# A change to a kernel

A Trainium2 kernel in raw Bass. Each change is traced through the code before it is run; then its result is given, and at the end why.

## The inputs

From the reference program:

~~~python
kernel_name = 'mk_decoder_preln_d2_seqx_r8_1da5e3'
~~~

The reference program's inputs, by name, type and shape:

~~~text
x: float32 [32, 64, 256]
ctx_2048: float32 [32, 64, 256]
L0_attn_wq_codes: float32 [256, 2048]
L0_attn_wq_scales: float32 [8, 2048]
L0_attn_bq: float32 [2048]
L0_attn_wk_codes: float32 [256, 2048]
L0_attn_wk_scales: float32 [8, 2048]
L0_attn_bk: float32 [2048]
L0_attn_wv_codes: float32 [256, 2048]
L0_attn_wv_scales: float32 [8, 2048]
L0_attn_bv: float32 [2048]
L0_attn_wo_codes: float32 [2048, 256]
L0_attn_wo_scales: float32 [64, 256]
L0_attn_bo: float32 [256]
L0_xattn_wq: float32 [256, 2048]
L0_xattn_wk: float32 [256, 512]
L0_xattn_wv: float32 [256, 512]
L0_xattn_wo: float32 [2048, 256]
L0_xattn_wk_ctx: float32 [256, 512]
L0_xattn_wv_ctx: float32 [256, 512]
L0_xattn_q_norm_w: float32 [128]
L0_xattn_k_norm_w: float32 [128]
L0_ffn_w_gate: float32 [256, 1024]
L0_ffn_w_up: float32 [256, 1024]
L0_ffn_w_down: float32 [1024, 256]
L1_attn_Wq: float32 [256, 256]
L1_attn_Wk: float32 [256, 64]
L1_attn_Wv: float32 [256, 64]
L1_attn_Wo: float32 [256, 256]
L1_ffn_gate_weight: float32 [32, 256]
L1_ffn_gate_up_proj: float32 [32, 192, 256]
L1_ffn_down_proj: float32 [32, 256, 96]
L1_ffn_similarity: float32 [32, 32]
~~~

## The kernel

This version passes the check below. Parts that the changes do not touch are left out, as marked.

~~~python
import numpy as np
from contextlib import ExitStack, contextmanager
import concourse.bass as bass
from concourse import mybir
F32 = mybir.dt.float32
F16 = mybir.dt.float16
I32 = mybir.dt.int32
BF16 = mybir.dt.bfloat16
ALU = mybir.AluOpType
ACT = mybir.ActivationFunctionType
AX = mybir.AxisListType
P = 128
B, S, D = 32, 64, 256
TOKENS = B * S
KD = D // P
TILES = TOKENS // P
SUBS = 4
STEPS = TILES // SUBS
TOK = SUBS * P
# ... lines 20 to 22 left out
        self.sem = core.sem(name)
        self.per = per
    def at(self, i, k):
        return i * self.per + (self.per + k)
# ... lines 27 to 52 left out
        self.nc, self.ctx, self.ins, self.out = nc, ctx, ins, out
        self.sems = []
        self.arena = ctx.enter_context(nc.sbuf_tensor("arena", [P, 205 * KB // 4], F32))
        self.ps = ctx.enter_context(nc.psum_tensor("ps", [P, 8, 512], F32))
# ... lines 57 to 59 left out
        self.ident = base.take([P, P], F32)
# ... lines 61 to 69 left out
    def sem(self, name):
        handle = self.nc.alloc_semaphore(name)
        self.sems.append(handle)
        return handle
# ... lines 74 to 84 left out
    for j, (src, hi, lo) in enumerate(jobs, first):
# ... lines 86 to 90 left out
    for j, (src, hi, lo) in enumerate(jobs, first):
        raw = core.staging[0:src.shape[0], j % 2, 0:src.shape[1]]
# ... lines 93 to 133 left out
def credit(eng, *tallies):
    for t in tallies:
        eng.sem_inc(t.sem, t.per)
# ... lines 137 to 139 left out
        last = nc.tensor.matmul(out, a, b, start=start and n == 0, stop=stop and n == len(pairs) - 1,
                                skip_group_check=not group)
# ... lines 142 to 169 left out
def attn_stage(core, w, jobs=(), first=0):
    nc, ps = core.nc, core.ps
    RING, SC, T, O, A = (0, 1), 2, 3, (4, 5), (6, 7)
    region = Region(core, AT_ATTN)
    sb = lambda shape, dt=F32: region.take(shape, dt)
    bias, bo = sb([P, 3, ATTN_HEADS]), sb([P, D])
    xT = [sb([P, STEPS, KD, TOK], F16) for p in range(2)]
    xnorm = sb([P, SUBS, D])
    codes, scales = (sb([P, ATTN_RAWS, CHUNK]) for _ in range(2))
    qT, kT = (sb([P, 2, TOK]) for _ in range(2))
    v = [sb([P, 2, SUBS, ATTN_GROUP * ATTN_HD], F16) for p in range(2)]
    top, total, inv = (sb([P, 2, SUBS]) for _ in range(3))
    shift, e, prob = (sb([P, 2, SUBS, S]) for _ in range(3))
# ... lines 183 to 188 left out
    sem = lambda name: core.sem("attn_" + name)
# ... lines 190 to 192 left out
    s_made = sem("made")
    s_normed, s_turned, s_hi, s_lo, s_biased = (sem(c) for c in ("normed", "x_turned", "x_hi", "x_lo", "biased"))
    q_ready, k_ready, v_ready, q_kept, k_kept, v_hi, v_lo = (sem(c) for c in ("q_ready", "k_ready", "v_ready", "q_kept", "k_kept", "v_hi", "v_lo"))
    scored, maxed, shifted, exped, summed, inverse, probs = (sem(c) for c in ("scored", "maxed", "shifted", "exped", "summed", "inverse", "probs"))
    turned, pT_hi, pT_lo, mixed, o_hi, o_lo, projected, added = (sem(c) for c in ("probs_turned", "pT_hi", "pT_lo", "mixed", "o_hi", "o_lo", "projected", "added"))
    s_stats, s_meaned = sem("stats"), sem("meaned")
    raw = w.raw(core)
# ... lines 200 to 211 left out
    with nc.Block() as block:
# ... lines 213 to 448 left out
        def _(pool):
            def make(j):
                src, sc, dst = raw[j]
# ... lines 452 to 475 left out
CROSS_HEADS, CROSS_KVH, CROSS_HD = 16, 4, 128
CROSS_REP = CROSS_HEADS // CROSS_KVH
CROSS_GW = CROSS_REP * CROSS_HD
CROSS_SCALE = 1.0 / float(np.sqrt(CROSS_HD))
# ... lines 480 to 485 stand in the diff
    def __init__(self, region):
        self.q = [region.take([P, KD, CROSS_HEADS * CROSS_HD], F16) for p in range(2)]
        self.kv = [region.take([P, 4, KD, CROSS_KVH * CROSS_HD], F16) for p in range(2)]
        self.out = [region.take([P, CROSS_HEADS, D], F16) for p in range(2)]
    def jobs(self, core):
# ... lines 491 to 496 left out
        for t in range(CROSS_HEADS):
            out += chunks(core.ins["L0_xattn_wo"][t * P:(t + 1) * P, :], [q[:, t, :] for q in self.out])
# ... lines 499 to 505 stand in the diff
    x_hi = tally("x_hi", SUBS)
# ... lines 507 to 513 stand in the diff
    roped = tally("roped", SUBS * CROSS_TURNS)
    joined = tally("joined", SUBS * CROSS_TURNS)
    scaled = tally("scaled", SUBS * CROSS_TURNS)
    turned, turn_kept = tally("turned", SUBS * CROSS_TURNS), tally("turn_kept", SUBS * CROSS_TURNS)
    scored = tally("scored", CROSS_UNITS)
    maxed, shifted, totalled, inverse = (tally(c, CROSS_UNITS) for c in ("maxed", "shifted", "totalled", "inverse"))
    exped = tally("exped", CROSS_UNITS)
    probs = tally("probs", CROSS_UNITS)
    p_turned, pT_kept = tally("p_turned", CROSS_UNITS), tally("pT_kept", CROSS_UNITS)
    mixed, o_hi, o_lo = tally("mixed", CROSS_UNITS), tally("o_hi", CROSS_UNITS), tally("o_lo", CROSS_UNITS)
    projected = tally("projected", CROSS_UNITS)
# ... lines 525 to 531 stand in the diff
            return region.take(shape, dt)
        xT = [sb(f"xT{p}", [P, 2, KD, P], F16) for p in range(2)]
# ... lines 534 to 546 stand in the diff
        shift, prob = (sb(c, [P, 2, 4, CROSS_KEYS], F32) for c in ("shift", "prob"))
        e = shift
        pT = sb("pT", [P, 2, 2, CROSS_REP * S], F32)
# ... lines 550 to 561 stand in the diff
        @block.sync
        def _(sp):
            for n, name in enumerate(("cos", "sin", "L0_xattn_q_norm_w", "L0_xattn_k_norm_w")):
                sp.dma_start(raw[:, n, :], core.ins[name]).then_inc(s_const, 16)
            sp.dma_start(maskf[:, :], core.ins["mask"]).then_inc(s_const, 16)
            stage_weights(core, sp, jobs, first)
# ... lines 568 to 581 stand in the diff
                        src = cT if g % 2 == 0 else xT
# ... lines 583 to 594 stand in the diff
                    k, s, g = unit(t, L_SCORE)
                    if alive(k):
# ... lines 597 to 603 stand in the diff
                                last = nc.tensor.matmul(ps[:, SC, c * CROSS_KEYS:(c + 1) * CROSS_KEYS], qT[:, k % 2, b, r * P:(r + 1) * P],
                                                        kT[:, s % 2, g, b, :], start=False, stop=True, skip_group_check=True)
                        last.then_inc(scored.sem, 1)
# ... lines 607 to 615 left out
                    if alive(k):
                        pe.wait_ge(probs.sem, probs.at(i, k + 1))
                        pe.wait_ge(pT_kept.sem, pT_kept.at(i, k))
                        for c in range(4):
                            last = nc.tensor.transpose(ps[:, PT, c * P:(c + 1) * P], prob[:, k % 2, c, :], core.ident[:, :])
                        last.then_inc(p_turned.sem, 1)
# ... lines 622 to 633 stand in the diff
                        if g == 0:
                            pe.wait_ge(added.sem, added.at(i, s))
                        for r in range(CROSS_REP):
                            last = product(nc, ps[:, ACC, 0:D], [q[:, k % 2, r, :] for q in oT], [q[:, g * CROSS_REP + r, :] for q in w.out],
                                           g == 0 and r == 0, g == CROSS_KVH - 1 and r == CROSS_REP - 1)
                        last.then_inc(projected.sem, 1)
# ... lines 640 to 689 stand in the diff
                        act.wait_ge(projected.sem, projected.at(i, k - 1))
                        nc.scalar.activation(oT[0][:, k % 2].rearrange("p r (b q) -> p b r q", b=2),
                                             ps[:, O, :].rearrange("p (b r q) -> p b r q", b=2, r=CROSS_REP), ACT.Copy).then_inc(o_hi.sem, 1)
                    k, s, g = unit(t, L_PTURN)
                    if alive(k):
                        act.wait_ge(p_turned.sem, p_turned.at(i, k + 1))
                        act.wait_ge(mixed.sem, mixed.at(i, k - 1))
# ... lines 697 to 714 stand in the diff
            settle(core, dve, "x")
            credit(dve, xn, x_lo, summed, rooted, roped, maxed, shifted, totalled, inverse, o_lo, added)
            half = CROSS_HD // 2
            def make_tables():
                dve.wait_ge(s_const, 80)
# ... lines 720 to 728 stand in the diff
                for t in range(CROSS_UNITS):
                    k, s, g = unit(t, 0)
                    if alive(k) and g == 0:
                        dve.wait_ge(xn_turned.sem, xn_turned.at(i, s - 1))
# ... lines 733 to 754 stand in the diff
                        sc = ps[:, SC, :].rearrange("p (c m) -> p c m", c=4)
                        dve.wait_ge(scored.sem, scored.at(i, k + 1))
                        nc.vector.tensor_reduce(top[:, k % 2, :], sc, AX.X, ALU.max).then_inc(maxed.sem, 1)
# ... lines 758 to 768 stand in the diff
                            dve.wait_ge(squared.sem, squared.at(i, CROSS_TURNS * s + n + 1))
                            if n == 0:
                                dve.wait_ge(rooted.sem, rooted.at(i, RSQRT_STEPS * (s - 1)))
                            nc.vector.tensor_reduce(sums[:, s % 2, row * CROSS_KVH:(row + 1) * CROSS_KVH],
                                                    square[:, n % 2, :].rearrange("p (r d) -> p r d", d=CROSS_HD), AX.X, ALU.add).then_inc(summed.sem, 1)
# ... lines 774 to 799 left out
        def _(pool):
# ... lines 801 to 805 left out
            load_context(1)
# ... lines 807 to 832 stand in the diff
                        src = cRaw[:, s % 2]
                        pool.wait_ge(s_ctx[s % 2], 16 * (tile // 2 + 1))
                        pool.wait_ge(kv_ready.sem, kv_ready.at(i, CROSS_KVH * (s - 1)))
                        pool.sem_inc(core.passed, 1)
# ... lines 837 to 855 left out
        self.down = [region.take([P, FFN_FFT, D], F16) for p in range(2)]
# ... lines 857 to 864 left out
def ffn_stage(core, w, jobs=(), first=0):
    nc, ps = core.nc, core.ps
    G, U, ACC, R = (0, 1), (2, 3), (4, 5), 6
    region = Region(core, AT_FFN)
    sb = lambda shape, dt=F32: region.take(shape, dt)
    xnorm = sb([P, SUBS, D])
    xT = [sb([P, 2, KD, TOK], F16) for p in range(2)]
# ... lines 872 to 878 left out
    sem = lambda name: core.sem("ffn_" + name)
    s_settled, s_normed, s_turned, s_xhi, s_xlo = (sem(c) for c in ("stats", "normed", "turned", "xhi", "xlo"))
    s_gate, s_up, s_silu, s_h, s_mag = (sem(c) for c in ("gate", "up", "silu", "h", "mag"))
    s_beats, s_votes, s_kept, s_hi, s_lo, s_down, s_added = (sem(c) for c in ("beats", "votes", "kept", "hi", "lo", "down", "added"))
    BEATS, VOTES = 4, 7
    with nc.Block() as block:
# ... lines 885 to 909 left out
        def _(dve):
            settle(core, dve, "ffn")
            dve.drain().then_inc(s_settled, 1)
            def x_lo(j, c):
# ... lines 914 to 1042 left out
CH_CH = 4
CH_SETS, CH_RGS, CH_HALF = 8, 4, 4
# ... lines 1045 to 1051 left out
CH_SCALE = 0.5
AT_CHANNEL_K = (26 * KB, 42 * KB)
class ChannelKeys:
    def __init__(self, core):
        self.rows = Region(core, AT_CHANNEL_K).take([P, CH_RING, CH_SETS, D], F16)
        self.split = core.nc.dram_tensor("ch_keys", (TILES, CH_HEADS, CH_KEYROWS, D), F16, kind="Internal").ap()
    def store(self, sp, tile, hi, lo, sem):
        for r, part in enumerate((hi, hi, lo)):
            sp.dma_start(self.split[tile, :, r * CH_CH:(r + 1) * CH_CH, :], part).then_inc(sem, 16)
# ... lines 1061 to 1065 left out
def channel_stage(core, keys):
    nc, ps = core.nc, core.ps
    A, T, O = (0, 2), (4, 5, 6), 7
    kp = keys.rows
    region = Region(core, (AT_CHANNEL_K[1], AT_CHANNEL[1]))
    sb = lambda shape, dt=F32: region.take(shape, dt)
    qp = sb([P, CH_RING, CH_SETS, D], F16)
    xnorm = sb([P, D])
# ... lines 1074 to 1084 left out
    sem = lambda name: core.sem("ch_" + name)
    pair = lambda name: [sem(name + "0"), sem(name + "1")]
    q_in, k_in, v_in, m_in, o_out, o_in, t_in, i_out = (pair(c) for c in ("q_in", "k_in", "v_in", "m_in", "o_out", "o_in", "t_in", "i_out"))
    s_norm, s_hi, s_lo, s_vset, s_ones, s_zero = (sem(c) for c in ("norm", "hi", "lo", "vset", "ones", "zero"))
    s_scored, s_maxed, s_scoredT, s_exped, s_mixed, s_okept = (sem(c) for c in ("scored", "maxed", "scoredT", "exped", "mixed", "okept"))
# ... lines 1090 to 1333 left out
ALIBI_PAIRS = 2
ALIBI_UNITS = SUBS * ALIBI_PAIRS
# ... lines 1336 to 1349 left out
def alibi_stage(core, w, keys):
    nc, ps = core.nc, core.ps
    LNB, QB, KB_, VB, SC, PT, O, ACC = range(8)
    tally = lambda name, per: Tally(core, "al_" + name, per)
    normed, x_lo = tally("normed", SUBS), tally("x_lo", SUBS)
    xn_turned, x_hi = tally("xn_turned", SUBS), tally("x_hi", SUBS)
    q_ready, k_ready, v_ready = (tally(c, SUBS) for c in ("q_ready", "k_ready", "v_ready"))
    q_kept, k_kept, v_kept = (tally(c, SUBS) for c in ("q_kept", "k_kept", "v_kept"))
    scored = tally("scored", ALIBI_UNITS)
    biased, maxed, shifted, totalled, inverse = (tally(c, ALIBI_UNITS) for c in ("biased", "maxed", "shifted", "totalled", "inverse"))
    exped, probs = tally("exped", ALIBI_UNITS), tally("probs", ALIBI_UNITS)
    p_turned, pT_kept = tally("p_turned", ALIBI_UNITS), tally("pT_kept", ALIBI_UNITS)
    mixed, o_hi, o_lo = tally("mixed", ALIBI_UNITS), tally("o_hi", ALIBI_UNITS), tally("o_lo", ALIBI_UNITS)
    projected, added = tally("projected", SUBS), tally("added", SUBS)
    s_const, s_zero = core.sem("al_const"), core.sem("al_zero")
# ... lines 1365 to 1367 left out
    L_TURN, L_PROJ, L_SCORE, L_PROB, L_PTURN, L_MIX, L_OUT = 1, 2, 4, 5, 7, 7, 8
    region = Region(core, AT_FFN)
    sb = lambda name, shape, dt: region.take(shape, dt)
    xT = [sb(f"xT{p}", [P, 2, KD, P], F16) for p in range(2)]
    xnorm = sb("xnorm", [P, 2, D], F32)
    qT = sb("qT", [P, 2, ALIBI_PAIRS, P], F32)
    kT = sb("kT", [P, 2, 2, 8, S], F32)
# ... lines 1375 to 1382 left out
    def unit(t, lag):
        k = t - lag
        return k, k // ALIBI_PAIRS, k % ALIBI_PAIRS
# ... lines 1386 to 1584 left out
MOE_EXPERTS, MOE_TOPK, MOE_PRIMARY, MOE_FF = 32, 8, 4, 96
MOE_SECOND = MOE_TOPK - MOE_PRIMARY
# ... lines 1587 to 1595 stand in the diff
        self.down = [region.take([P, MOE_UNITS, D], F16) for p in range(2)]
    def jobs(self, core):
# ... lines 1598 to 1600 left out
        src = core.ins["L1_ffn_down_proj"].rearrange("f u d -> f (u d)")
        out += chunks(src, [q.rearrange("f u d -> f (u d)") for q in self.down])
        return out
def moe_schedule():
    backs, done = [], 0
# ... lines 1606 to 1611 left out
    backs.append([])
# ... lines 1613 to 1619 stand in the diff
    xT = [sb([P, 2, KD, TOK], F16) for p in range(2)]
# ... lines 1621 to 1623 left out
    s4 = sb([P, SUBS])
# ... lines 1625 to 1638 left out
    rest = sb([P, SUBS * MOE_SECOND])
# ... lines 1640 to 1647 stand in the diff
    sem = lambda name: core.sem("moe_" + name)
# ... lines 1649 to 1657 stand in the diff
        for j in range(STEPS):
            first = (-3, MOE_ROUTE_FIRST)[j] if j < 2 else (j - 1) * MOE_UNITS + MOE_ROUTE_AT
# ... lines 1660 to 1662 left out
    with nc.Block() as block:
        @block.sync
# ... lines 1665 to 1679 stand in the diff
            def route(j, t):
                if t in (1, 2):
# ... lines 1682 to 1688 stand in the diff
                if t == 4:
# ... lines 1690 to 1706 left out
                if t == 14:
# ... lines 1708 to 1710 left out
                    last.then_inc(s_cwturned, 1)
            def project(n, off, bank, ready):
                j, ee = n // MOE_UNITS, n % MOE_UNITS
                col = ee * 2 * P + off
# ... lines 1715 to 1726 stand in the diff
                if ee == 0:
                    pe.wait_ge(s_added, SUBS * j)
# ... lines 1729 to 1734 left out
            for n in range(MOE_ALL + 3):
# ... lines 1736 to 1738 left out
                if n < MOE_ALL:
                    if n % MOE_UNITS == 0:
                        pe.wait_ge(s_xlo, KD * (n // MOE_UNITS + 1))
# ... lines 1742 to 1755 stand in the diff
                if n >= 1:
                    for b in backs[n - 1]:
                        down(b)
        @block.scalar
        def _(act):
            def x_hi(j, c):
# ... lines 1762 to 1765 left out
            def route(j, t):
                if t in (1, 2):
                    x_hi(j, t - 1)
                if t == 5:
                    act.wait_ge(s_route, MOE_R_ALL * j + MOE_R_SHIFT)
                    nc.scalar.activation(pr, pr, ACT.Exp).then_inc(s_rexp, 1)
                if t == 8:
                    act.wait_ge(s_sec, j + 1)
# ... lines 1774 to 1782 stand in the diff
                    act.wait_ge(s_down, b - 3)
                nc.scalar.activation(hT[0][:, b % 4, :], h[:, b % MOE_HELD, :], ACT.Copy).then_inc(s_hi, 1)
# ... lines 1785 to 1801 left out
        def _(dve):
# ... lines 1803 to 1805 left out
            def step(instruction):
                nonlocal done
                done += 1
# ... lines 1809 to 1815 stand in the diff
                nc.vector.tensor_scalar(unit_diag, core.ident, -1.0, 1.0, ALU.mult, ALU.add).then_inc(s_setup, 1)
                dve.wait_ge(s_setup, 4)
                nc.vector.tensor_tensor(simdiag, simdiag, unit_diag, ALU.mult).then_inc(s_setup, 1)
# ... lines 1819 to 1866 left out
            def route(j, t):
# ... lines 1868 to 1894 left out
                    router_combine()
# ... lines 1896 to 1904 stand in the diff
                if n >= MOE_HELD:
                    dve.wait_ge(s_hi, n - MOE_HELD + 1)
                    dve.wait_ge(s_lo, n - MOE_HELD + 1)
                nc.vector.tensor_tensor(h[:, n % MOE_HELD, :], ps[:, U[n % 2], :], silu[:, n % 2, :], ALU.mult).then_inc(s_gated, 1)
# ... lines 1909 to 1916 stand in the diff
            def add(j):
                dve.wait_ge(s_down, MOE_UNITS * (j + 1))
# ... lines 1919 to 1938 left out
def build(nc, ins, out):
    with ExitStack() as ctx:
        core = Core(nc, ctx, ins, out)
# ... lines 1942 to 1948 left out
        first = [sum(len(j) for j in later[:n]) for n in range(3)]
# ... lines 1950 to 1961 left out
def constants():
    half = CROSS_HD // 2
# ... lines 1964 to 1966 left out
    sine = np.sin(angle)
# ... lines 1968 to 1981 stand in the diff
        "headmask": f32(row[:, None] // ALIBI_HD == np.arange(8)[None]),
        "cos": f32(np.tile(np.cos(angle), (2, 1))),
        "sin": f32(np.tile(sine, (2, 1))),
# ... lines 1985 to 1991 stand in the diff
    from concourse.bass_utils import run_bass_kernel_spmd
# ... lines 1993 to 2014 left out
    ins = {name: nc.dram_tensor(f"in_{name}", arrays[f"in_{name}"].shape, mybir.dt.from_np(arrays[f"in_{name}"].dtype),
                                kind="ExternalInput").ap() for name in a}
# ... lines 2017 to 2020 left out
~~~

## The check

Each version is built for the chip and then run in the instruction-level simulator with its race detector on. The run must end, and the outputs must be finite and agree with the reference within bounds. A version can fail by a data race, a semaphore race, a deadlock, NaN or inf, wrong values, a read of memory that it has not written, or a refusal by the build. The simulator fills memory that was never written with NaN and refuses most reads of bytes that still belong to an earlier tile.

## Change 1, to the kernel above

~~~diff
--- before.py
+++ after.py
@@ -480,6 +480,7 @@
 CROSS_RMS_EPS = 1e-6
 CROSS_UNITS = SUBS * CROSS_KVH
 CROSS_TURNS = 2 + CROSS_KVH
+CROSS_RING = 2 * CROSS_TURNS
 CROSS_NORMS = 2 * CROSS_KVH + CROSS_HEADS
 CROSS_KEYS = 2 * S
 class CrossWeights:
@@ -499,7 +500,8 @@
         return out
 def cross_stage(core, w, jobs=(), first=0):
     nc, ps = core.nc, core.ps
-    QP, KVP, TQ, SC, PT, O, ACC, LNB = range(8)
+    QP, KVP, SC, PT, O, ACC = range(6)
+    TQ = (6, 7)
     tally = lambda name, per: Tally(core, "x_" + name, per)
     xn = tally("xn", SUBS)
     xn_turned = tally("xn_turned", SUBS)
@@ -507,7 +509,7 @@
     x_lo = tally("x_lo", SUBS)
     c_hi, c_lo = tally("c_hi", SUBS), tally("c_lo", SUBS)
     kv_ready, q_ready = tally("kv_ready", CROSS_UNITS), tally("q_ready", CROSS_UNITS)
-    kv_kept, q_kept = tally("kv_kept", CROSS_UNITS), tally("q_kept", CROSS_UNITS)
+    v_kept = tally("v_kept", 2 * SUBS)
     squared = tally("squared", SUBS * CROSS_TURNS)
     summed = tally("summed", SUBS * CROSS_TURNS)
     rooted = tally("rooted", SUBS * RSQRT_STEPS)
@@ -525,7 +527,7 @@
     added = tally("added", SUBS)
     s_ctx = [core.sem("x_ctx0"), core.sem("x_ctx1")]
     s_const, s_tables = core.sem("x_const"), core.sem("x_tables")
-    L_TURN, L_PROJ, L_ROPE, L_FLIP, L_SCORE, L_PROB, L_PTURN, L_MIX, L_OUT = 1, 4, 8, 9, 11, 12, 13, 14, 15
+    L_TURN, L_PROJ, L_SCALE, L_FLIP, L_SCORE, L_PROB, L_PTURN, L_MIX, L_OUT = 2, 4, 8, 9, 11, 12, 13, 14, 15
     region = Region(core, AT_CROSS)
     with ExitStack() as own:
         def sb(name, shape, dt):
@@ -534,13 +536,11 @@
         cT = [sb(f"cT{p}", [P, 2, KD, P], F16) for p in range(2)]
         xnorm = sb("xnorm", [P, 2, D], F32)
         root = sb("root", [P, 3, CROSS_NORMS], F32)
-        qs = sb("qs", [P, 2, CROSS_KVH, CROSS_GW], F32)
-        ks = sb("ks", [P, 2, CROSS_KVH * CROSS_HD], F32)
         cRaw = sb("cRaw", [P, 2, KD, P], F32)
         v = sb("v", [P, SUBS, 2, CROSS_KVH * CROSS_HD], F32)
         square = sb("square", [P, 2, CROSS_GW], F32)
         sums, rms = sb("sums", [P, 2, CROSS_NORMS], F32), sb("rms", [P, 2, CROSS_NORMS], F32)
-        ropeA, ropeB = sb("ropeA", [P, 4, CROSS_GW], F32), sb("ropeB", [P, 2, CROSS_GW], F32)
+        ropeA, ropeB = sb("ropeA", [P, CROSS_RING, CROSS_GW], F32), sb("ropeB", [P, 2, CROSS_GW], F32)
         kT = sb("kT", [P, 2, CROSS_KVH, 2, CROSS_KEYS], F32)
         qT = sb("qT", [P, 2, 2, CROSS_REP * S], F32)
         top, total, inv = (sb(c, [P, 2, 4], F32) for c in ("top", "total", "inv"))
@@ -550,12 +550,18 @@
         oT = [sb(f"oT{p}", [P, 2, CROSS_REP, P], F16) for p in range(2)]
         raw = sb("raw", [P, 4, CROSS_HD], F32)
         table = sb("table", [P, 2, 2, CROSS_HD], F32)
-        mask = sb("mask", [P, 4, CROSS_KEYS], BF16)
-        maskf = sb("maskf", [P, CROSS_KEYS], F32)
+        mask = sb("mask", [P, 4, S], BF16)
+        maskf = sb("maskf", [P, S], F32)
         ident = sb("ident", [P, P], BF16)
         block = own.enter_context(nc.Block())
         def turns_at(g):
             return ([0, 1], [2], [3, 4], [5])[g]
+        def made_at(g):
+            return ([0, 2], [1, 3], [4], [5])[g]
+        def made(s, u):
+            return CROSS_TURNS * s + (0, 2, 1, 3, 4, 5)[u]
+        def flip_bank(s, u):
+            return TQ[(7 * s + (0, 1, 3, 4, 5, 6)[u]) % 2]
         def unit(t, lag):
             k = t - lag
             return k, k // CROSS_KVH, k % CROSS_KVH
@@ -568,14 +574,24 @@
         @block.tensor
         def _(pe):
             credit(pe, xn_turned, kv_ready, q_ready, turned, scored, p_turned, mixed, projected)
+            def flip(i, s, u, alive):
+                n = CROSS_TURNS * s + u
+                pe.wait_ge(scaled.sem, scaled.at(i, n + 1))
+                if u != 3:
+                    pe.wait_ge(turn_kept.sem, turn_kept.at(i, n - 1))
+                elif alive(CROSS_KVH * (s + 2)):
+                    pe.wait_ge(x_lo.sem, x_lo.at(i, s + 3))
+                for r in range(CROSS_REP):
+                    last = nc.tensor.transpose(ps[:, flip_bank(s, u), r * P:(r + 1) * P], ropeA[:, made(s, u) % CROSS_RING, r * CROSS_HD:(r + 1) * CROSS_HD], core.ident[:, :])
+                last.then_inc(turned.sem, 1)
             def body(i, alive):
                 for t in range(CROSS_UNITS):
                     k, s, g = unit(t, L_TURN)
                     if alive(k) and g == 0:
                         pe.wait_ge(xn.sem, xn.at(i, s + 1))
-                        pe.wait_ge(x_lo.sem, x_lo.at(i, s))
+                        pe.wait_ge(turn_kept.sem, turn_kept.at(i, CROSS_TURNS * (s - 2) + 1))
                         for c in range(KD):
-                            last = nc.tensor.transpose(ps[:, LNB, c * P:(c + 1) * P], xnorm[:, s % 2, c * P:(c + 1) * P], core.ident[:, :])
+                            last = nc.tensor.transpose(ps[:, TQ[s % 2], c * P:(c + 1) * P], xnorm[:, s % 2, c * P:(c + 1) * P], core.ident[:, :])
                         last.then_inc(xn_turned.sem, 1)
                     k, s, g = unit(t, L_PROJ)
                     if alive(k):
@@ -583,12 +599,14 @@
                         if g == 0:
                             pe.wait_ge(c_lo.sem, c_lo.at(i, s + 1))
                             pe.wait_ge(x_lo.sem, x_lo.at(i, s + 1))
-                        pe.wait_ge(kv_kept.sem, kv_kept.at(i, k))
+                        if g in (1, 2):
+                            pe.wait_ge(roped.sem, roped.at(i, made(s, g - 1) + 1))
+                        else:
+                            pe.wait_ge(v_kept.sem, v_kept.at(i, 2 * s + g // 3))
                         for c in range(KD):
                             last = product(nc, ps[:, KVP, :], [q[:, s % 2, c, :] for q in src], [q[:, g, c, :] for q in w.kv], c == 0, c == KD - 1)
                         last.then_inc(kv_ready.sem, 1)
-                        pe.wait_ge(q_kept.sem, q_kept.at(i, k))
-                        pe.wait_ge(squared.sem, squared.at(i, CROSS_TURNS * s + min(g, 2) + g))
+                        pe.wait_ge(roped.sem, roped.at(i, made(s, g + 1) + 1 if g > 0 else CROSS_TURNS * s))
                         for c in range(KD):
                             last = product(nc, ps[:, QP, :], [q[:, s % 2, c, :] for q in xT], [q[:, c, g * CROSS_GW:(g + 1) * CROSS_GW] for q in w.q], c == 0, c == KD - 1)
                         last.then_inc(q_ready.sem, 1)
@@ -597,7 +615,7 @@
                         pe.wait_ge(s_tables, 1)
                         pe.wait_ge(turn_kept.sem, turn_kept.at(i, CROSS_TURNS * s + g + 3))
                         pe.wait_ge(shifted.sem, shifted.at(i, k))
-                        nc.tensor.matmul(ps[:, SC, :], ident[:, :], mask[:, :, :].rearrange("p a b -> p (a b)"), start=True, stop=False, skip_group_check=True)
+                        nc.tensor.matmul(ps[:, SC, :].rearrange("p (c m) -> p c m", c=4)[:, :, S:CROSS_KEYS], ident[:, :], mask[:, :, :], start=True, stop=False, skip_group_check=True)
                         for b in range(2):
                             for r in range(2):
                                 c = b * 2 + r
@@ -622,12 +640,7 @@
                     k, s, g = unit(t, L_FLIP)
                     if alive(k):
                         for u in turns_at(g)[0:1]:
-                            n = CROSS_TURNS * s + u
-                            pe.wait_ge(scaled.sem, scaled.at(i, n + 1))
-                            pe.wait_ge(turn_kept.sem, turn_kept.at(i, n))
-                            for r in range(CROSS_REP):
-                                last = nc.tensor.transpose(ps[:, TQ, r * P:(r + 1) * P], ropeA[:, n % 4, r * CROSS_HD:(r + 1) * CROSS_HD], core.ident[:, :])
-                            last.then_inc(turned.sem, 1)
+                            flip(i, s, u, alive)
                     k, s, g = unit(t, L_OUT)
                     if alive(k):
                         pe.wait_ge(o_lo.sem, o_lo.at(i, k + 1))
@@ -640,50 +653,45 @@
                     k, s, g = unit(t, L_FLIP)
                     if alive(k):
                         for u in turns_at(g)[1:2]:
-                            n = CROSS_TURNS * s + u
-                            pe.wait_ge(scaled.sem, scaled.at(i, n + 1))
-                            pe.wait_ge(turn_kept.sem, turn_kept.at(i, n))
-                            for r in range(CROSS_REP):
-                                last = nc.tensor.transpose(ps[:, TQ, r * P:(r + 1) * P], ropeA[:, n % 4, r * CROSS_HD:(r + 1) * CROSS_HD], core.ident[:, :])
-                            last.then_inc(turned.sem, 1)
+                            flip(i, s, u, alive)
             steps(pe, body)
         @block.scalar
         def _(act):
-            credit(act, x_hi, kv_kept, q_kept, squared, turn_kept, exped, pT_kept, o_hi)
+            credit(act, x_hi, v_kept, squared, turn_kept, exped, pT_kept, o_hi)
+            def keep_turn(i, s, u):
+                act.wait_ge(turned.sem, turned.at(i, CROSS_TURNS * s + u + 1))
+                bank = ps[:, flip_bank(s, u), :]
+                if u < 2:
+                    act.wait_ge(scored.sem, scored.at(i, CROSS_KVH * (s - 1)))
+                    nc.scalar.activation(kT[:, s % 2, :, :, u * S:(u + 1) * S], bank.rearrange("p (g b m) -> p g b m", g=CROSS_KVH, b=2), ACT.Copy).then_inc(turn_kept.sem, 1)
+                else:
+                    kq = CROSS_KVH * s + u - 2
+                    act.wait_ge(scored.sem, scored.at(i, kq - 1))
+                    nc.scalar.activation(qT[:, kq % 2].rearrange("p b (r q) -> p r b q", r=CROSS_REP),
+                                         bank.rearrange("p (r b q) -> p r b q", r=CROSS_REP, b=2), ACT.Copy).then_inc(turn_kept.sem, 1)
             def body(i, alive):
                 for t in range(CROSS_UNITS):
                     k, s, g = unit(t, L_TURN)
                     if alive(k) and g == 0:
                         act.wait_ge(xn_turned.sem, xn_turned.at(i, s + 1))
                         act.wait_ge(q_ready.sem, q_ready.at(i, CROSS_KVH * (s - 1)))
-                        nc.scalar.activation(xT[0][:, s % 2], ps[:, LNB, 0:D].rearrange("p (c q) -> p c q", c=KD), ACT.Copy).then_inc(x_hi.sem, 1)
+                        nc.scalar.activation(xT[0][:, s % 2], ps[:, TQ[s % 2], 0:D].rearrange("p (c q) -> p c q", c=KD), ACT.Copy).then_inc(x_hi.sem, 1)
                     k, s, g = unit(t, L_PROJ)
                     if alive(k):
                         act.wait_ge(kv_ready.sem, kv_ready.at(i, k + 1))
                         if g < 2:
-                            n = CROSS_TURNS * s + 2 * g
-                            act.wait_ge(roped.sem, roped.at(i, CROSS_TURNS * (s - 1) + g + 1))
-                            nc.scalar.activation(ks[:, g, :], ps[:, KVP, :], ACT.Copy)
+                            n = made(s, g)
                             act.wait_ge(summed.sem, summed.at(i, n - 1))
                             nc.scalar.activation(square[:, n % 2, :], ps[:, KVP, :], ACT.Square, scale=CROSS_SCALE).then_inc(squared.sem, 1)
-                            act.wait_ge(squared.sem, squared.at(i, n + 1))
-                            act.sem_inc(kv_kept.sem, 1)
                         else:
                             half = g - 2
                             act.wait_ge(mixed.sem, mixed.at(i, CROSS_KVH * (s - 3)))
                             nc.scalar.activation(v[half * S:(half + 1) * S, s % SUBS, 0, :], ps[0:S, KVP, :], ACT.Copy)
-                            nc.scalar.activation(v[half * S:(half + 1) * S, s % SUBS, 1, :], ps[S:P, KVP, :], ACT.Copy).then_inc(kv_kept.sem, 1)
+                            nc.scalar.activation(v[half * S:(half + 1) * S, s % SUBS, 1, :], ps[S:P, KVP, :], ACT.Copy).then_inc(v_kept.sem, 1)
                         act.wait_ge(q_ready.sem, q_ready.at(i, k + 1))
-                        n = CROSS_TURNS * s + min(g + 1, 2) + g
-                        act.wait_ge(roped.sem, roped.at(i, CROSS_TURNS * (s - 2) + g + 3))
-                        nc.scalar.activation(qs[:, s % 2, g, :], ps[:, QP, :], ACT.Copy).then_inc(q_kept.sem, 1)
+                        n = made(s, g + 2)
                         act.wait_ge(summed.sem, summed.at(i, n - 1))
                         nc.scalar.activation(square[:, n % 2, :], ps[:, QP, :], ACT.Square, scale=CROSS_SCALE).then_inc(squared.sem, 1)
-                    k, s, g = unit(t, L_SCORE)
-                    if alive(k):
-                        act.wait_ge(shifted.sem, shifted.at(i, k + 1))
-                        act.wait_ge(probs.sem, probs.at(i, k - 1))
-                        nc.scalar.activation(e[:, k % 2], shift[:, k % 2], ACT.Exp, scale=CROSS_SCALE).then_inc(exped.sem, 1)
                     k, s, g = unit(t, L_MIX)
                     if alive(k):
                         act.wait_ge(mixed.sem, mixed.at(i, k + 1))
@@ -697,18 +705,17 @@
                         nc.scalar.activation(pT[:, k % 2], ps[:, PT, :].rearrange("p (b n) -> p b n", b=2), ACT.Copy).then_inc(pT_kept.sem, 1)
                     k, s, g = unit(t, L_FLIP)
                     if alive(k):
-                        for u in turns_at(g):
-                            n = CROSS_TURNS * s + u
-                            act.wait_ge(turned.sem, turned.at(i, n + 1))
-                            if u < 2:
-                                act.wait_ge(scored.sem, scored.at(i, CROSS_KVH * (s - 1)))
-                                nc.scalar.activation(kT[:, s % 2, :, :, u * S:(u + 1) * S],
-                                                     ps[:, TQ, :].rearrange("p (g b m) -> p g b m", g=CROSS_KVH, b=2), ACT.Copy).then_inc(turn_kept.sem, 1)
-                            else:
-                                kq = CROSS_KVH * s + u - 2
-                                act.wait_ge(scored.sem, scored.at(i, kq - 1))
-                                nc.scalar.activation(qT[:, kq % 2].rearrange("p b (r q) -> p r b q", r=CROSS_REP),
-                                                     ps[:, TQ, :].rearrange("p (r b q) -> p r b q", r=CROSS_REP, b=2), ACT.Copy).then_inc(turn_kept.sem, 1)
+                        for u in turns_at(g)[0:1]:
+                            keep_turn(i, s, u)
+                    k, s, g = unit(t, L_SCORE)
+                    if alive(k):
+                        act.wait_ge(shifted.sem, shifted.at(i, k + 1))
+                        act.wait_ge(probs.sem, probs.at(i, k - 1))
+                        nc.scalar.activation(e[:, k % 2], shift[:, k % 2], ACT.Exp, scale=CROSS_SCALE).then_inc(exped.sem, 1)
+                    k, s, g = unit(t, L_FLIP)
+                    if alive(k):
+                        for u in turns_at(g)[1:2]:
+                            keep_turn(i, s, u)
             steps(act, body)
         @block.vector
         def _(dve):
@@ -720,9 +727,9 @@
                 for n in range(2):
                     nc.vector.tensor_tensor(table[:, n, 0, :], raw[:, 0, :], raw[:, 2 + n, :], ALU.mult)
                     for a, b in ((0, half), (half, 0)):
-                        nc.vector.tensor_tensor(table[:, n, 1, a:a + half], raw[:, 1, a:a + half], raw[:, 2 + n, b:b + half], ALU.mult)
+                        nc.vector.tensor_tensor(table[:, n, 1, b:b + half], raw[:, 1, a:a + half], raw[:, 2 + n, b:b + half], ALU.mult)
                 nc.vector.tensor_copy(ident[:, :], core.ident[:, :])
-                nc.vector.tensor_copy(mask[:, :, :], maskf[:, :].unsqueeze(1).broadcast_to([P, 4, CROSS_KEYS]))
+                nc.vector.tensor_copy(mask[:, :, :], maskf[:, :].unsqueeze(1).broadcast_to([P, 4, S]))
                 dve.drain().then_inc(s_tables, 1)
                 dve.wait_ge(s_tables, 1)
             def body(i, alive):
@@ -733,22 +740,25 @@
                         normalise(core, dve, xnorm[:, s % 2, :], i * SUBS + s).then_inc(xn.sem, 1)
                     if alive(t) and not alive(-1) and t == 1:
                         make_tables()
-                    k, s, g = unit(t, L_ROPE)
-                    if alive(k):
-                        for u in turns_at(g):
-                            n = CROSS_TURNS * s + u
-                            src = ks[:, u, :] if u < 2 else qs[:, s % 2, u - 2, :]
+                    k, s, g = unit(t, L_TURN)
+                    if alive(k) and g == 0:
+                        dve.wait_ge(x_hi.sem, x_hi.at(i, s + 1))
+                        nc.vector.tensor_tensor(xT[1][:, s % 2], ps[:, TQ[s % 2], 0:D].rearrange("p (c q) -> p c q", c=KD),
+                                                xT[0][:, s % 2], ALU.subtract).then_inc(x_lo.sem, 1)
+                    k, s, g = unit(t, L_PROJ)
+                    if alive(k):
+                        for u in made_at(g):
+                            n = made(s, u)
                             tab = table[:, 1 if u < 2 else 0]
-                            dve.wait_ge(turned.sem, turned.at(i, n - 3))
+                            dve.wait_ge(squared.sem, squared.at(i, n + 1))
+                            dve.wait_ge(turned.sem, turned.at(i, CROSS_TURNS * (s - 2) + u + 1))
                             dve.wait_ge(joined.sem, joined.at(i, n - 1))
-                            a4, b4, s4 = (q.rearrange("p (r d) -> p r d", d=CROSS_HD) for q in (ropeA[:, n % 4, :], ropeB[:, n % 2, :], src))
+                            a4, b4, s4 = (q.rearrange("p (r d) -> p r d", d=CROSS_HD) for q in (ropeA[:, n % CROSS_RING, :], ropeB[:, n % 2, :], ps[:, KVP if u < 2 else QP, :]))
                             if u == 0:
                                 last = nc.vector.tensor_tensor(a4, s4, raw[:, 3, :].unsqueeze(1).broadcast_to([P, CROSS_REP, CROSS_HD]), ALU.mult)
                             else:
                                 nc.vector.tensor_tensor(a4, s4, tab[:, 0, :].unsqueeze(1).broadcast_to([P, CROSS_REP, CROSS_HD]), ALU.mult)
-                                for a, b in ((0, half), (half, 0)):
-                                    last = nc.vector.tensor_tensor(b4[:, :, a:a + half], s4[:, :, b:b + half],
-                                                                   tab[:, 1, a:a + half].unsqueeze(1).broadcast_to([P, CROSS_REP, half]), ALU.mult)
+                                last = nc.vector.tensor_tensor(b4, s4, tab[:, 1, :].unsqueeze(1).broadcast_to([P, CROSS_REP, CROSS_HD]), ALU.mult)
                             last.then_inc(roped.sem, 1)
                     k, s, g = unit(t, L_SCORE)
                     if alive(k):
@@ -758,11 +768,6 @@
                         dve.wait_ge(maxed.sem, maxed.at(i, k + 1))
                         dve.wait_ge(probs.sem, probs.at(i, k - 1))
                         nc.vector.tensor_tensor(shift[:, k % 2], sc, spread(top[:, k % 2, :], CROSS_KEYS), ALU.subtract).then_inc(shifted.sem, 1)
-                    k, s, g = unit(t, 1)
-                    if alive(k) and g == 0:
-                        dve.wait_ge(x_hi.sem, x_hi.at(i, s + 1))
-                        nc.vector.tensor_tensor(xT[1][:, s % 2], ps[:, LNB, 0:D].rearrange("p (c q) -> p c q", c=KD),
-                                                xT[0][:, s % 2], ALU.subtract).then_inc(x_lo.sem, 1)
                     k, s, g = unit(t, L_PROJ)
                     if alive(k):
                         for n, row in {0: [(0, 0), (1, 2)], 1: [(2, 1), (3, 3)], 2: [(4, 4)], 3: [(5, 5)]}[g]:
@@ -807,26 +812,32 @@
             for i in range(STEPS + 1):
                 alive = (lambda k: k >= 0) if i == 0 else (lambda k: k < 0) if i == STEPS else (lambda k: True)
                 for t in range(CROSS_UNITS):
-                    k, s, g = unit(t, L_ROPE)
+                    k, s, g = unit(t, L_SCALE)
                     if alive(k):
                         if g == 0:
                             pool.wait_ge(rooted.sem, rooted.at(i, RSQRT_STEPS * (s + 1)))
                         for u in turns_at(g):
-                            n = CROSS_TURNS * s + u
-                            pool.wait_ge(roped.sem, roped.at(i, n + 1))
-                            a = ropeA[:, n % 4, :]
-                            if u > 0:
-                                nc.gpsimd.tensor_tensor(a, a, ropeB[:, n % 2, :], ALU.add).then_inc(joined.sem, 1)
-                                pool.wait_ge(joined.sem, joined.at(i, n + 1))
-                            else:
-                                pool.sem_inc(joined.sem, 1)
-                            a4 = a.rearrange("p (r d) -> p r d", d=CROSS_HD)
+                            a4 = ropeA[:, made(s, u) % CROSS_RING, :].rearrange("p (r d) -> p r d", d=CROSS_HD)
+                            pool.wait_ge(joined.sem, joined.at(i, made(s, u) + 1))
+                            pool.wait_ge(roped.sem, roped.at(i, made(s, u) + 1))
                             nc.gpsimd.tensor_tensor(a4, a4, spread(rms[:, s % 2, u * CROSS_KVH:(u + 1) * CROSS_KVH], CROSS_HD), ALU.mult).then_inc(scaled.sem, 1)
                     k, s, g = unit(t, L_PROB)
                     if alive(k):
                         pool.wait_ge(inverse.sem, inverse.at(i, k + 1))
                         pool.wait_ge(p_turned.sem, p_turned.at(i, k - 1))
                         nc.gpsimd.tensor_tensor(prob[:, k % 2], e[:, k % 2], spread(inv[:, k % 2, :], CROSS_KEYS), ALU.mult).then_inc(probs.sem, 1)
+                    k, s, g = unit(t, L_PROJ)
+                    if alive(k):
+                        for u in made_at(g):
+                            n = made(s, u)
+                            pool.wait_ge(roped.sem, roped.at(i, n + 1))
+                            a4, b4 = (q.rearrange("p (r d) -> p r d", d=CROSS_HD) for q in (ropeA[:, n % CROSS_RING, :], ropeB[:, n % 2, :]))
+                            if u > 0:
+                                half = CROSS_HD // 2
+                                nc.gpsimd.tensor_tensor(a4[:, :, 0:half], a4[:, :, 0:half], b4[:, :, half:CROSS_HD], ALU.add)
+                                nc.gpsimd.tensor_tensor(a4[:, :, half:CROSS_HD], a4[:, :, half:CROSS_HD], b4[:, :, 0:half], ALU.add).then_inc(joined.sem, 1)
+                            else:
+                                pool.sem_inc(joined.sem, 1)
                     k, s, g = unit(t, 0)
                     if alive(k) and g == 0:
                         tile = i * SUBS + s
@@ -1587,9 +1598,10 @@
 MOE_UNITS = MOE_EXPERTS * MOE_FF // P
 MOE_ALL = STEPS * MOE_UNITS
 MOE_THRESHOLD = 0.5
-MOE_AHEAD = 14
+MOE_AHEAD = 15
 MOE_HELD = 18
-MOE_ROUTE_FIRST, MOE_ROUTE_AT = 11, 8
+MOE_ROUTE_FIRST, MOE_ROUTE_AT = 11, 6
+MOE_SPREAD = 4
 class MoeWeights:
     def __init__(self, region):
         self.up = [region.take([P, KD, MOE_UNITS * 2 * P], F16) for p in range(2)]
@@ -1613,7 +1625,7 @@
     return backs
 def moe_stage(core, w):
     nc, ps = core.nc, core.ps
-    G, U, CW, ACC, R = (0, 1), (2, 3), 4, (5, 6), 7
+    G, U, ACC, R = (0, 1), (2, 3), (5, 6), 7
     region = Region(core, AT_MOE)
     sb = lambda shape, dt=F32: region.take(shape, dt)
     xnorm = sb([P, SUBS, D])
@@ -1640,8 +1652,9 @@
     coef = sb([P, SUBS, MOE_TOPK])
     extra = sb([P, SUBS, MOE_PRIMARY])
     comb = sb([P, SUBS, MOE_EXPERTS])
-    cwT = sb([P, 2, TOK], F16)
-    select = sb([P, MOE_UNITS, P], F16)
+    cwT = sb([MOE_EXPERTS, TOK])
+    spread_cw = sb([P, MOE_SPREAD, TOK])
+    cw_rows = nc.dram_tensor("moe_cw", (STEPS, MOE_EXPERTS, TOK), F32, kind="Internal").ap()
     silu = sb([P, 2, TOK])
     h = sb([P, MOE_HELD, TOK])
     hT = [sb([P, 4, TOK], F16) for p in range(2)]
@@ -1649,9 +1662,10 @@
     s_const, s_out, s_setup = sem("const"), sem("out"), sem("setup")
     s_normed, s_turned, s_xhi, s_xlo = (sem(c) for c in ("normed", "turned", "xhi", "xlo"))
     s_routed, s_rexp, s_route, s_sec, s_sec_kept, s_similar = (sem(c) for c in ("routed", "rexp", "route", "sec", "sec_kept", "similar"))
-    s_cwturned, s_cwhi, s_cwlo = (sem(c) for c in ("cwturned", "cwhi", "cwlo"))
+    s_cwturned, s_cwkept, s_cwout = (sem(c) for c in ("cwturned", "cwkept", "cwout"))
+    s_cw = [sem(f"cw{n}") for n in range(MOE_SPREAD)]
     s_gate, s_up, s_silu, s_gated = (sem(c) for c in ("gate", "up", "silu", "gated"))
-    s_cw, s_weighed, s_hi, s_lo, s_down, s_added = (sem(c) for c in ("cw", "weighed", "hi", "lo", "down", "added"))
+    s_weighed, s_hi, s_lo, s_down, s_added = (sem(c) for c in ("weighed", "hi", "lo", "down", "added"))
     backs = moe_schedule()
     def route_steps(n):
         out = []
@@ -1665,15 +1679,29 @@
         def _(sp):
             sp.dma_start(router_raw, core.ins["L1_ffn_gate_weight"].rearrange("(k p) e -> p k e", p=P)).then_inc(s_const, 16)
             sp.dma_start(iota, core.ins["iota"]).then_inc(s_const, 16)
-            sp.dma_start(select, core.ins["select"]).then_inc(s_const, 16)
             sp.wait_ge(s_setup, 1)
             for m in range(MOE_SECOND):
                 r = slice(m * MOE_EXPERTS, (m + 1) * MOE_EXPERTS)
                 sp.dma_start(simdiag[r, r], core.ins["L1_ffn_similarity"]).then_inc(s_const, 16)
             out = core.out.rearrange("(t p) d -> p t d", p=P)
-            for j in range(STEPS):
+            def store(j):
                 sp.wait_ge(s_added, SUBS * (j + 1))
                 sp.dma_start(out[:, j * SUBS:(j + 1) * SUBS, :], core.x[:, j * SUBS:(j + 1) * SUBS, :]).then_inc(s_out, 16)
+            for b in range(MOE_ALL):
+                j, ee = b // MOE_UNITS, b % MOE_UNITS
+                if ee == 0:
+                    sp.wait_ge(s_cwkept, j + 1)
+                    sp.dma_start(cw_rows[j], cwT).then_inc(s_cwout, 16)
+                    sp.wait_ge(s_cwout, 16 * (j + 1))
+                if b >= MOE_SPREAD:
+                    sp.wait_ge(s_weighed, b - MOE_SPREAD + 1)
+                first = ee * P // MOE_FF
+                cut = (first + 1) * MOE_FF - ee * P
+                sp.dma_start(spread_cw[0:cut, b % MOE_SPREAD], cw_rows[j, first].partition_broadcast(cut)).then_inc(s_cw[b % MOE_SPREAD], 16)
+                sp.dma_start(spread_cw[cut:P, b % MOE_SPREAD], cw_rows[j, first + 1].partition_broadcast(P - cut)).then_inc(s_cw[b % MOE_SPREAD], 16)
+                if j > 0 and ee == MOE_SPREAD - 1:
+                    store(j - 1)
+            store(STEPS - 1)
             sp.wait_ge(s_out, 16 * STEPS)
         @block.tensor
         def _(pe):
@@ -1682,7 +1710,7 @@
                     c = t - 1
                     pe.wait_ge(s_normed, SUBS * (j + 1))
                     pe.wait_ge(s_xlo, KD * j + c)
-                    pe.wait_ge(s_cwlo, j)
+                    pe.wait_ge(s_cwkept, j)
                     for s in range(SUBS):
                         last = nc.tensor.transpose(ps[:, R, s * P:(s + 1) * P], xnorm[:, s, c * P:(c + 1) * P], core.ident)
                     last.then_inc(s_turned, 1)
@@ -1715,12 +1743,6 @@
                 for c in range(KD):
                     last = product(nc, ps[:, bank[n % 2], :], [q[:, c, col:col + P] for q in w.up], [q[:, j % 2, c, :] for q in xT], c == 0, c == KD - 1)
                 last.then_inc(ready, 1)
-            def weigh(b):
-                j, ee = b // MOE_UNITS, b % MOE_UNITS
-                if ee == 0:
-                    pe.wait_ge(s_cwlo, j + 1)
-                pe.wait_ge(s_weighed, b)
-                nc.tensor.matmul(ps[:, CW, :], select[0:2 * MOE_EXPERTS, ee, :], cwT[0:2 * MOE_EXPERTS, j % 2, :], start=True, stop=True).then_inc(s_cw, 1)
             def down(b):
                 j, ee = b // MOE_UNITS, b % MOE_UNITS
                 pe.wait_ge(s_lo, b + 1)
@@ -1742,14 +1764,10 @@
                     if n >= 2:
                         pe.wait_ge(s_silu, n - 1)
                     project(n, 0, G, s_gate)
-                for b in backs[n][0:1]:
-                    weigh(b)
                 if n < MOE_ALL:
                     if n >= 2:
                         pe.wait_ge(s_gated, n - 1)
                     project(n, P, U, s_up)
-                for b in backs[n][1:2]:
-                    weigh(b)
                 for j, t in route_steps(n):
                     if j == 0:
                         route(j, t)
@@ -1774,9 +1792,9 @@
                     nc.scalar.activation(hotT, ps[:, R, :].rearrange("p (s q) -> p s q", s=SUBS), ACT.Copy).then_inc(s_sec_kept, 1)
                 if t == 14:
                     act.wait_ge(s_cwturned, j + 1)
-                    if j >= 2:
-                        act.wait_ge(s_cw, MOE_UNITS * (j - 1))
-                    nc.scalar.activation(cwT[0:MOE_EXPERTS, j % 2, :], ps[0:MOE_EXPERTS, R, :], ACT.Copy).then_inc(s_cwhi, 1)
+                    if j >= 1:
+                        act.wait_ge(s_cwout, 16 * j)
+                    nc.scalar.activation(cwT, ps[0:MOE_EXPERTS, R, :], ACT.Copy).then_inc(s_cwkept, 1)
             def hi(b):
                 act.wait_ge(s_weighed, b + 1)
                 if b >= 4:
@@ -1809,7 +1827,7 @@
                 instruction.then_inc(s_route, 1)
                 dve.wait_ge(s_route, done)
             def set_up():
-                dve.wait_ge(s_const, 16 * 7)
+                dve.wait_ge(s_const, 16 * 6)
                 nc.vector.tensor_copy(router[0], router_raw).then_inc(s_setup, 1)
                 dve.wait_ge(s_setup, 2)
                 nc.vector.tensor_tensor(router[1], router_raw, router[0], ALU.subtract).then_inc(s_setup, 1)
@@ -1896,9 +1914,6 @@
                 if t == 13:
                     router_weigh()
                     assert done == MOE_R_ALL * (j + 1), done
-                if t == 14:
-                    dve.wait_ge(s_cwhi, j + 1)
-                    nc.vector.tensor_tensor(cwT[MOE_EXPERTS:2 * MOE_EXPERTS, j % 2, :], ps[0:MOE_EXPERTS, R, :], cwT[0:MOE_EXPERTS, j % 2, :], ALU.subtract).then_inc(s_cwlo, 1)
             def gated(n):
                 dve.wait_ge(s_silu, n + 1)
                 dve.wait_ge(s_up, n + 1)
@@ -1909,8 +1924,8 @@
             def weigh(b):
                 hv = h[:, b % MOE_HELD, :]
                 dve.wait_ge(s_gated, b + 1)
-                dve.wait_ge(s_cw, b + 1)
-                nc.vector.tensor_tensor(hv, ps[:, CW, :], hv, ALU.mult).then_inc(s_weighed, 1)
+                dve.wait_ge(s_cw[b % MOE_SPREAD], 32 * (b // MOE_SPREAD + 1))
+                nc.vector.tensor_tensor(hv, spread_cw[:, b % MOE_SPREAD], hv, ALU.mult).then_inc(s_weighed, 1)
             def lo(b):
                 dve.wait_ge(s_hi, b + 1)
                 nc.vector.tensor_tensor(hT[1][:, b % 4, :], h[:, b % MOE_HELD, :], hT[0][:, b % 4, :], ALU.subtract).then_inc(s_lo, 1)
@@ -1968,14 +1983,12 @@
     sine[:, :half] *= -1
     query, key = np.arange(P) % S, np.arange(S)
     future = key[None, :] > query[:, None]
-    mask = np.concatenate([np.zeros((P, S)), np.where(future, -1e9, 0.0)], 1)
+    mask = np.where(future, -1e9, 0.0)
     start = 2.0 ** (-2.0 ** (-(np.log2(ALIBI_HEADS) - 3)))
     slopes = np.array([start * start ** n for n in range(ALIBI_KVH)], np.float32)
     rel = (key[None, :] - query[:, None]).astype(np.float32)
     alibi = np.where(future[:, None, :], np.float32(-1e30), slopes[None, :, None] * rel[:, None, :])
     row = np.arange(P)
-    column = np.arange(MOE_EXPERTS * MOE_FF) // MOE_FF
-    select = (row[:, None] % MOE_EXPERTS == column[None]) & (row[:, None] < 2 * MOE_EXPERTS)
     f32 = lambda a: np.ascontiguousarray(a, dtype=np.float32)
     return {
         "ident": np.eye(P, dtype=np.float32),
@@ -1985,7 +1998,6 @@
         "mask": f32(mask),
         "alibi": f32(alibi),
         "iota": f32(np.tile(np.arange(MOE_EXPERTS), (P, 1))),
-        "select": np.ascontiguousarray(select.reshape(P, MOE_UNITS, P), dtype=np.float16),
     }
 def kernel(**inputs):
     import concourse.bacc as bacc
~~~

### Trace

1. The diff in order.
   - `CROSS_RING = 12` is added. Banks become QP 0, KVP 1, SC 2, PT 3, O 4, ACC 5 and TQ (6, 7). LNB goes.
   - `kv_kept` and `q_kept` give way to `v_kept` (per 8). L_TURN goes from 1 to 2 and L_ROPE becomes L_SCALE 8.
   - `qs` and `ks` go, `ropeA` grows to 12 slots, and `mask` and `maskf` shrink to 64 keys. `made_at`, `made` and `flip_bank` are new.
   - PE: `flip`, new waits for xn, KVP and QP, and the mask matmul covers half the columns.
   - ACT: the copies to `ks` and `qs` go. `keep_turn` is split around the exp.
   - DVE: the swapped sine table, rope straight out of PSUM at L_PROJ, and x_lo moved.
   - Pool: the join moves to L_PROJ in two half adds, and the scale stays at lag 8.
   - MoE: `select`, the CW matmul and the hi/lo `cwT` go. A DRAM round trip through `cw_rows`, 4 slots of `spread_cw` and `s_cw[4]` come. Schedule constants and host constants change.

2. Space. Cross drops 16384+4096 bytes, adds 8*2048 = 16384, and the masks shrink, so it gets smaller. MoE drops 6144+2048 and adds 2048+8192, a growth of 2048 bytes. The MoE total cannot be formed from the printed lines.

3. Is the half mask sound? The first matmul has `start=True` on columns 64..127 of each 128. The Trainium skill's PSUM page says such a matmul clears the bits of the whole bank in the written quadrants. The scores then overwrite columns 0..63 and add onto 64..127. The old mask had zeros in columns 0..63, so the values agree.

4. Rope values. For a=0, b=half, `table[:, n, 1, b:b+half]` is sin[low]*w[high]. It multiplies s4[high], and Pool adds b4[high] into a4[low]. That equals the old b4[low] = s4[high]*sin[low]*w[high]. The other half mirrors it. Each DVE instruction has one PSUM tensor input.

5. Projection banks. `made` maps u to (0,2,1,3,4,5).
   - KVP at g=1 waits for roped 6s+1 (u0), and at g=2 for 6s+3 (u1). At g=0 and 3 it waits for v_kept 2s and 2s+1.
   - QP at g=0 waits for 6s, and at g=1,2,3 for 6s+2, 6s+4 and 6s+5.
   - Each rope waits for its own `squared`, so ACT has left the bank before DVE reads it.
   - The ring slot of (s,u) was used by (s-2,u), and DVE waits for `turned.at(i, 6(s-2)+u+1)`. These close.

6. Turn banks. Flips run at t=4s+9 (u0, u1), 4s+10 (u2), 4s+11 (u3, u4) and 4s+12 (u5). xn of s+2 is transposed at t=4s+10, before u2, because L_TURN stands first in PE's body. The order is u0, u1, xn(s+2), u2, u3, u4, u5. With s=0:
   - u0 bank 6, u1 bank 7, xn(2) `TQ[2%2]` = 6, u2 (0+3)%2 → bank 7, u3 bank 6, u4 bank 7, u5 bank 6.
   
   Each user must wait for the one two places before it.

7. The waits, with s=0.
   - u0 waits for count -1, which covers u4 of s-1. u1 waits for 0, which covers u5 of s-1.
   - xn(2) waits for `6*(2-2)+1` = 1, so u0 is kept. u3 waits for `x_lo.at(i, 3)`, so xn(2) has been read. u4 waits for 3 (u2 kept), u5 for 4 (u3 kept).
   - u2 has n=2 and waits for `turn_kept.at(i, n - 1)`, count 1. That says only u0 is kept. Its bank 7 was last filled by u1, whose release is count 2.

8. Does another wait on PE imply that u1 is kept? ACT at t=9 runs TURN, PROJ, MIX, PTURN, keep u0, exp, then keep u1 last. PE's waits from flip u1 to flip u2 at t=10:
   - xn(2): `xn` (DVE) and count 1.
   - PROJ k=6, s=1, g=2: roped 9 and 10. They need ACT's squares of t=9 at the latest, which precede keep u1.
   - SCORE k=-1: turn_kept 6*(-1)+3+3 = 0, and `shifted.at(i, -1)`, which is DVE at t=9.
   - PTURN k=-3: probs of -3, which need the exp that ACT issued at t=8, and pT_kept.
   - flip u2: `scaled.at(i, 3)`, from Pool at t=9, which follows rope and join done long before.
   
   None needs an ACT instruction after keep u1. The same numbers hold for s=1 (u2 at t=14, count 7 against 8 needed) and s=3 (count 19 against 20). At i=0 the units with negative k are not alive, so even fewer waits stand in the way.

9. The mix lines on PE (607 to 615) are left out. A mix at t=10 concerns k=-4. Its `pT` is kept by ACT at t=9 in the PTURN block, and `o_hi` of k=-5 is in the MIX block at t=9. Both precede keep u1, so natural waits there do not help.

10. The consequence: `keep_turn` for u1 reads bank 7 into kT while PE's transposes of u2 may write bank 7. ACT's keep u1 also sits behind an exp that waits for `shifted`, so it can be late. The two accesses are unordered in one bank and the same quadrants, and the Trainium skill's PSUM page names such an overlap as a collision.

11. Joins. Pool formerly waited for `joined` after each add. Now u5 of s-1 ends with `then_inc(joined.sem, 1)` and the next entry, u0 of s, is `pool.sem_inc(joined.sem, 1)`. Pool waits for roped 6s+1 between them, and DVE's rope u0 needs joined only up to 6s-1. So u5's add may be unfinished when the bare increment is issued, and DVE's wait for joined 6s could be met by either. Whether the checker orders a bare increment behind an engine instruction is not printed. This is a second, less certain suspicion.

12. MoE slices. ee=0: first 0, cut 96, rest 32 from row 1. ee=1: row 1, cut 64. ee=2: row 2, cut 32. ee=23: row 30, cut 32, rest row 31. All lie in bounds and fill 128 partitions.

13. MoE semaphores. Each slot gains 32 per use, and DVE waits for 32*(b//4+1). SP refills slot b only after `s_weighed` b-3, so fills of one slot never overlap. `cw_rows[j]` is read after `s_cwout` 16(j+1), and ACT rewrites `cwT` after 16j. Constants: router, iota and 4 similarity loads make 6, matching `16 * 6`. SP blocks in `store(j-1)` only after issuing b=24j+3. PE's down(24j) itself needs the same `s_added`. The placement of `add` on DVE is left out.

14. Weighing. The arithmetic holds and the MoE part shows no certain fault. The u2 flip lacks one count of `turn_kept` on every sample and schedule, so a race between PE and ACT over a TQ bank is the leading forecast. The joined increment ranks second, as a semaphore race.

Verdict before the run: it fails with a data race (chance of passing: 17 in 100).

### Result

The version failed with a semaphore race.

~~~text
SemaphoreRace: Pool (I-11943) increments semaphore 118:x_joined from 30 to 31 and is not ordered after DVE (I-10576)'s wait for it >= 30, which can be met by Pool (I-11934) (incremented it to 30) and also by this update: on hardware the wait may pass after either.
~~~

## Trying a fix

Step 11 found it: DVE's wait for 30 is `joined.at(0, 6)`, Pool I-11934 is u5's add, I-11943 is the bare increment for u0, s=1. Pool must first wait for its preceding join. Step 7's u2 flip, one `turn_kept` count short, is mended too.

~~~diff
--- before.py
+++ after.py
@@ -579,5 +579,5 @@
                 pe.wait_ge(scaled.sem, scaled.at(i, n + 1))
                 if u != 3:
-                    pe.wait_ge(turn_kept.sem, turn_kept.at(i, n - 1))
+                    pe.wait_ge(turn_kept.sem, turn_kept.at(i, n if u == 2 else n - 1))
                 elif alive(CROSS_KVH * (s + 2)):
                     pe.wait_ge(x_lo.sem, x_lo.at(i, s + 3))
@@ -838,4 +838,5 @@
                                 nc.gpsimd.tensor_tensor(a4[:, :, half:CROSS_HD], a4[:, :, half:CROSS_HD], b4[:, :, 0:half], ALU.add).then_inc(joined.sem, 1)
                             else:
+                                pool.wait_ge(joined.sem, joined.at(i, n))
                                 pool.sem_inc(joined.sem, 1)
                     k, s, g = unit(t, 0)
~~~

Pool's wait for `joined.at(i, n)` orders the bare increment after the add that DVE counted; that add is already issued, so no cycle forms. The u2 flip now waits until u1 is kept, and ACT's keep of u1 needs only work that PE issues earlier. No counts or space change. The remaining risk is another fault hidden behind these two, likely in the MoE schedule or in lines left out. Chance of passing: 76 in 100.

The patched version passed the check.

The run confirms that the patched version passes the check; it was not run on a chip. The wait for `joined.at(i, n)` cures the reported fault and gives up only that Pool may issue the bare increment before its preceding add completes. The `turn_kept` hunk gives up an overlap of the u2 flip with u1's copy. No run tested either hunk alone, and no message reports the flip's race, so its need rests on the printed code.

## Why change 1 failed

The Trainium skill's PSUM page gives the rule: an increment done by the sequencer follows the dispatch of earlier instructions, not their completion. If the bare one fires first, it supplies the count that the wait expects, and DVE may overwrite `ropeB[:, 1, :]` while the add of n = 5 (s=0, u=5) still reads it. With the new wait, every way to meet DVE's wait implies a finished add. By that page a chip could be harmed too (not run).

The kernel before the change also had a bare increment, but waited for `joined.at(i, n + 1)` after every add.

The trace in hindsight. Step 11 reached the cause, then left open whether a bare increment is ordered behind an engine instruction. The page named above, which steps 3 and 10 already use, answers that it is not. The step also stopped short of the buffer: the wait guards `ropeB[:, n % 2, :]`, which step 5 did not examine.

Step 14 ranked it second without placing it in time. The increment for s=1 comes at t=8 (`L_PROJ` 4, k=4); the first u2 flip comes at t=10 (`L_FLIP` 9, k=1). Both lack an order on every schedule, so the earlier one should have led.

The missing count in steps 7 and 8 fits the printed code: u2 needs `turn_kept` at 2 and waited for 1. No run reports that race. The patched version does not have it, since it waits for `n if u == 2 else n - 1`.

To carry over. When a change removes the wait after an engine instruction's increment, check each bare `sem_inc` on the same semaphore. Against each wait that does not count it but could be met by it in place of a counted increment, it must be ordered either after that wait or after the increments which that wait counted. Here a wait for the preceding count gives the second. Rank it against other faults by when in the run each first occurs.
